# A change to a kernel

A Trainium2 kernel in raw Bass. Each change is traced through the code before it is run; then its result is given, and at the end why.

## The inputs

From the reference program:

~~~python
kernel_name = 'mk_hybrid_d1_jaxref_r8_d9f480'
~~~

The reference program's inputs, by name, type and shape:

~~~text
L0_attn_a_x: float32 [1, 2048, 128]
L0_attn_a_W_Q: float32 [128, 128]
L0_attn_a_W_K: float32 [128, 128]
L0_attn_a_W_V: float32 [128, 128]
L0_attn_a_W_O: float32 [128, 128]
L0_attn_b_w_qkv: float32 [384, 128]
L0_attn_b_w_out: float32 [128, 128]
L0_ffn_W_r: float32 [128, 128]
L0_ffn_W_k: float32 [128, 128]
L0_ffn_W_v: float32 [128, 128]
L0_ffn_mu_r: float32 [128]
L0_ffn_mu_k: float32 [128]
~~~

## The kernel

This version passes the check below. Parts that the changes do not touch are left out, as marked.

~~~python
from contextlib import ExitStack
import numpy as np
import concourse.bass as bass
# ... lines 4 to 14 stand in the diff
H = 16
HD = D // H
TILES = T // P
CH = 512
# ... lines 19 to 42 stand in the diff
            return ctx.enter_context(nc.sbuf_tensor(name, shape, dt))
# ... lines 44 to 56 stand in the diff
        w = sb("w", [P, N_W], F32)
        cs = sb("cs", [P, N_C], F32)
        cb = sb("cb", [P, N_B], BF16)
        stats = sb("stats", [P, NCH, TPC, 6], F32)
        mv = sb("mv", [P, NCH, TPC, 2], F32)
        veps = sb("veps", [P, NCH, TPC], F32)
        rstd = sb("rstd", [P, NCH, TPC], F32)
# ... lines 64 to 118 stand in the diff
        bq_psum, bk_psum, bv_psum, rot_parts_q, rot_parts_k, bv_ready, rot_ready, rot_last, feat_act, feat_ready, qft_psum, qft_ready, kv_psum, kv_ready = sems(
            "bq_psum bk_psum bv_psum rot_parts_q rot_parts_k bv_ready rot_ready rot_last feat_act feat_ready qft_psum qft_ready kv_psum kv_ready")
        n_psum, n_ready, nt_psum, nt_ready, y2_psum, y2_added = sems("n_psum n_ready nt_psum nt_ready y2_psum y2_added")
        ident = cs[:, C_ID:C_ID + P]
        block = ctx.enter_context(nc.Block())
        def kbs(c):
            return TPC * (c + 1)
# ... lines 126 to 134 left out
        def probs_slot(i):
            if i % 4 == 1:
                return x[:, :, :].rearrange("p t d -> p (t d)").rearrange("p (h q) -> p h q", h=4)
            k = (0, 0, 1, 2)[i % 4]
            return probs[:, k * 4 * CH:(k + 1) * 4 * CH].rearrange("p (h q) -> p h q", h=4)
        def at_least(eng, s, count):
            if count > 0:
                eng.wait_ge(s, count)
        def cols(n):
            return slice(CH * n, CH * (n + 1))
        def tiles(n):
            return slice(TPC * n, TPC * (n + 1))
        def ln_apply(engine, waits, l, n, dst):
            waits.wait_ge(ln_rstd[l], n + 1)
            for j in range(TPC):
                ins = engine.tensor_scalar(dst[:, P * j:P * (j + 1)], x[:, TPC * n + j, :], negmean[:, n, j:j + 1],
                                           rstd[:, n, j:j + 1], ALU.add, ALU.mult)
            ins.then_inc(xh_ready[l] if l != LN1 else ln1_ready[n], 1)
        def each(*stages):
            for stage in stages:
                for n in range(NCH):
                    stage(n)
# ... lines 157 to 163 left out
        def trail(first, second):
            for n in range(NCH + 1):
                if n < NCH:
                    first(n)
                if n:
                    second(n - 1)
        def low(n):
            return n
        def high(n):
            return 4 + n
        def key_blocks(c):
            full = [(kb, 0) for kb in range(TPC * c)]
            diagonal = [(TPC * c + j, P * j) for j in range(TPC)]
            if not full:
# ... lines 178 to 245 stand in the diff
            od = out.rearrange("(t p) d -> p t d", p=P)
            for n in range(NCH):
                sp.wait_ge(f_added, NCH + n + 1)
                sp.dma_start(od[:, tiles(n), :], x[:, tiles(n), :]).then_inc(stored, 16)
            sp.wait_ge(stored, 16 * NCH)
        @block.gpsimd
        def _(pool):
            nc.gpsimd.memset(neghalf[:], -0.5).then_inc(pool_ready, 1)
            nc.gpsimd.memset(vaug[:], 1.0).then_inc(pool_ready, 1)
# ... lines 255 to 258 left out
            def shift_of(l, n):
                rstd_of(l, n)
                pool.wait_ge(ln_rstd[l], n + 1)
                nc.gpsimd.tensor_tensor(shift_by[:, n], negmean[:, n], rstd[:, n], ALU.mult).then_inc(ln_shift[l], 1)
            def shift(f, n):
                pool.wait_ge(xt_ready[(LN2, LN4)[f]], n + 1)
                nc.gpsimd.tensor_scalar(prev_r[:, cols(n)], xt_f[:, cols(n)], omu[:, 0:1], 0.0, ALU.mult, ALU.add).then_inc(shifted, 1)
            def turned_qk(n):
# ... lines 267 to 283 stand in the diff
                turned_qk(n)
            each(lambda n: shift_of(LN4, n), lambda n: shift(1, n))
        @block.scalar
        def _(act):
            act.wait_ge(pool_ready, 1)
            nc.scalar.activation(warm[:, 0:1], neghalf[:, 0:1], ACT.Exp).then_inc(exp_done, 3)
# ... lines 290 to 315 stand in the diff
                    slot = probs_slot(i)
                    for u in range(2):
                        n = 2 * i + u
                        if u == 0:
                            act.wait_ge(pv_done, k0 + (i + 1))
                        act.wait_ge(s_done, k0 * 2 + n + 1)
                        b = 2 * score_buffer(c, n)
# ... lines 323 to 329 stand in the diff
                for j in range(TPC):
                    t = TPC * n + j
                    ins = nc.scalar.activation(xh[:, P * t:P * (t + 1)], x[:, t, :], ACT.Identity,
                                               bias=shift_by[:, n, j:j + 1], scale=rstd[:, n, j:j + 1])
                ins.then_inc(xh_ready[l], 1)
            def load_table(f):
                nc.scalar.activation(warm[:, 0:1], neghalf[:, 0:1], f)
            def relu(f, n):
                act.wait_ge(fk_psum, NCH * f + n + 1)
                nc.scalar.activation(relu_k[:, cols(n)], ps[:, high(n), :], ACT.Relu).then_inc(relu_ready, 1)
            def gate(f, n):
                act.wait_ge(fr_psum, NCH * f + n + 1)
                nc.scalar.activation(gate_r[:, cols(n)], ps[:, low(n), :], ACT.Sigmoid).then_inc(gate_ready, 1)
# ... lines 343 to 374 left out
        def _(dve):
            steps = [0]
            def then(ins):
                steps[0] += 1
                ins.then_inc(dve_step, 1)
                dve.wait_ge(dve_step, steps[0])
            def ln_stats(l, n):
# ... lines 382 to 384 left out
                for j in range(TPC):
                    dve.wait_ge(dve_step, steps[0] - TPC + 1 + j)
                    ins = nc.vector.bn_aggr(mv[:, n, j, :], stats[:, n, j, :])
                then(ins)
                nc.vector.tensor_scalar(negmean[:, n], mv[:, n, :, 0], -1.0, None, ALU.mult)
                nc.vector.tensor_scalar(veps[:, n], mv[:, n, :, 1], EPS, None, ALU.add).then_inc(ln_var[l], 1)
            def ln1_stats(n):
                dve.wait_ge(x_loaded[n], 16)
                ln_stats(LN1, n)
# ... lines 394 to 468 stand in the diff
                        continue
                    slot = probs_slot(i)[:, :, w0:w0 + P]
                    dve.wait_ge(exp_done, k0 * 2 + (3 + 2 * (i + 1)))
                    nc.vector.tensor_tensor(slot, slot, cs[:, C_TRI:C_TRI + P].unsqueeze(1).broadcast_to([P, 4, P]),
# ... lines 473 to 491 stand in the diff
            nc.vector.tensor_scalar(w_mu[:, 1], w[:, W_KK:W_KK + D], omu[:, 1:2], None, ALU.mult).then_inc(mu_ready, 1)
            normalize(NCH, 0)
            def add_y(n):
                dve.wait_ge(x_again[n], 16)
                dve.wait_ge(y_psum, n + 1)
                nc.vector.tensor_tensor(x[:, tiles(n), :], ps[:, high(n), :].rearrange("p (t d) -> p t d", t=TPC), x[:, tiles(n), :],
                                        ALU.add).then_inc(y_added, 1)
                dve.wait_ge(y_added, n + 1)
                ln_stats(LN2, n)
            def mix_r(f, n):
                dve.wait_ge(shifted, NCH * f + n + 1)
                nc.vector.scalar_tensor_tensor(mix_rt[:, cols(n)], xt_f[:, 1 + CH * n:1 + CH * (n + 1)], w[:, MU_R:MU_R + 1],
                                               prev_r[:, cols(n)], ALU.mult, ALU.add).then_inc(mixed, 1)
# ... lines 505 to 567 left out
        def _(pe):
            def turn(src, bank, done):
                for j in range(TPC):
                    ins = nc.tensor.transpose(ps[:, bank, P * j:P * (j + 1)], src[:, P * j:P * (j + 1)], ident)
                ins.then_inc(done, 1)
            def natural(bank, src, c0):
                for j in range(TPC):
                    ins = nc.tensor.matmul(ps[:, bank, P * j:P * (j + 1)], src[:, P * j:P * (j + 1)], w[:, c0:c0 + D],
                                           start=True, stop=True)
                return ins
            def turn_ln1(n):
                pe.wait_ge(ln1_ready[n], 1)
                at_least(pe, xt_ready[LN1], n)
                turn(xh_a[:, cols(n)], 0, xt_psum[LN1])
# ... lines 582 to 678 stand in the diff
            def group(c, g, nxt):
                for i in range(2, kbs(c)):
                    score(c, g, i, 0)
                    weigh(c, g, i - 2)
# ... lines 683 to 689 stand in the diff
                        score(*nxt, j, 0)
                    weigh(c, g, kbs(c) - 2 + j)
# ... lines 692 to 708 stand in the diff
            def turn_att(n):
                stage((o_norm, G * (n + 1) + 2), (exp_done, 3 + 2 * kbs_before(NCH)))
                for j in range(TPC):
                    for g in range(G):
                        a = P * (1 + G * n + g) + 32 * j
                        ins = nc.tensor.matmul(ps[32 * g:32 * (g + 1), low(n), P * j:P * (j + 1)], att[:, a:a + 32], ident,
                                               start=True, stop=True)
                ins.then_inc(att_psum, 1)
            def project(n):
                stage((att_ready, n + 1), (o_norm, G * NCH + 2) if n == NCH - 1 else (ot_ready, G * NCH + 1))
                natural(high(n), att_t[:, cols(n)], W_O).then_inc(y_psum, 1)
# ... lines 720 to 722 left out
            def mix_k_in(f, n):
                stage((xt_ready[(LN2, LN4)[f]], n + 1), ((y_added, y2_added)[f], n + 1))
                pe.wait_ge(mu_ready, 1)
                for i in range(2):
                    ins = nc.tensor.matmul(ps[:, high(n), :], w_mu[:, i], xt_f[:, CH * n + 1 - i:CH * (n + 1) + 1 - i],
                                           start=(i == 0), stop=(i == 1))
                ins.then_inc(fk_psum, 1)
            def mix_r_in(f, n):
                stage((mixed, NCH * f + n + 1), (xt_ready[(LN2, LN4)[f]], n + 1))
                ins = natural(low(n), mix_rt[:, cols(n)], W_R)
# ... lines 733 to 803 left out
            keep_clock(4, low(NCH - 1))
            in_turn(but_first(turn_ln4), lambda n: mix_k_in(1, n), lambda n: mix_rv(1, n))
# ... lines 806 to 818 stand in the diff
    ang = np.arange(T, dtype=f)[:, None] * inv[None, :]
    cos, sin = np.cos(ang), np.sin(ang)
    cos, sin = np.concatenate([cos, cos], 1), np.concatenate([-sin, sin], 1)
    for base, tab, s in ((C_CQ, cos, HD ** -0.5), (C_SQ, sin, HD ** -0.5), (C_CK, cos, 1.0), (C_SK, sin, 1.0)):
        c[:, base:base + TILES * HD] = (tab * f(s)).reshape(TILES, P, HD).transpose(1, 0, 2).reshape(P, -1)
# ... lines 824 to 855 stand in the diff
        + [np.asarray(L0_ffn_mu_r)[:, None], np.asarray(L0_ffn_mu_k)[:, None]], axis=1)
    consts, consts_b, krows, qrows = constants()
# ... lines 858 to 867 left out
~~~

## The check

Each version is built for the chip and then run in the instruction-level simulator with its race detector on. The run must end, and the outputs must be finite and agree with the reference within bounds. A version can fail by a data race, a semaphore race, a deadlock, NaN or inf, wrong values, a read of memory that it has not written, or a refusal by the build. The simulator fills memory that was never written with NaN and refuses most reads of bytes that still belong to an earlier tile.

## Change 1, to the kernel above

~~~diff
--- before.py
+++ after.py
@@ -4,11 +4,11 @@
 from concourse import mybir
 F32 = mybir.dt.float32
 BF16 = mybir.dt.bfloat16
+F32R = mybir.dt.float32r
 I32 = mybir.dt.int32
 ALU = mybir.AluOpType
 ACT = mybir.ActivationFunctionType
 AX = mybir.AxisListType
-RMAX = bass.bass_isa.ReduceOp.max
 P = 128
 T = 2048
 D = 128
@@ -19,24 +19,27 @@
 NCH = T // CH
 TPC = CH // P
 G = H // 4
+PAIRS = H // 2
 EPS = 1e-5
-PARTS = 3
-PAIR_ROWS = PARTS * PARTS * HD
-POS_ROWS = 12
-SHIFT_ROW = 96
-ROWS = SHIFT_ROW + PARTS
-CONST_ROWS = ROWS - PAIR_ROWS
-SHIFT = 32.0
+HALVES = 2
+PROD_ROWS = HALVES * HALVES * HD
+POS_ROWS = 4
+SHIFT_ROW = PROD_ROWS + POS_ROWS
+ROWS = SHIFT_ROW + HALVES
+CONST_ROWS = ROWS - PROD_ROWS
+SIDE = 64
 BOUND = 30.0
 V1 = HD + 1
 WARM_UP = 2
 W_Q, W_K, W_V, W_O, W_R, W_KK, W_VV, W_QKV, W_OUT, MU_R, MU_K = (
     0, 128, 256, 384, 512, 640, 768, 896, 1280, 1408, 1409)
 N_W = 1410
-C_ID, C_TRI, C_BLK, C_HM, C_CQ, C_SQ, C_CK, C_SK = 0, 128, 256, 384, 400, 528, 656, 784
-N_C = 912
-B_ID, B_TRI, B_HN = 0, 128, 256
-N_B = 288
+W_FIRST = W_O
+C_ID, C_SAME, C_TRI, C_BLK, C_HM, C_CQ, C_SQ, C_CK, C_SK = 0, 128, 256, 384, 512, 528, 656, 784, 912
+N_C = 1040
+C_FIRST = C_TRI
+B_ID, B_TRI = 0, 128
+N_B = 256
 def program(nc, x_in, w_in, c_in, cb_in, krow_in, qrow_in, out):
     with ExitStack() as ctx:
         def sb(name, shape, dt):
@@ -44,13 +47,9 @@
         def sem(name):
             return ctx.enter_context(nc.semaphore(name))
         ps = ctx.enter_context(nc.psum_tensor("ps", [P, 8, CH], F32))
-        kk = sb("kk", [P, H * T], BF16)
-        qq = sb("qq", [P, H * T], BF16)
         probs = sb("probs", [P, 3 * 4 * CH], F32)
         x = sb("x", [P, TILES, D], F32)
         vaug = sb("vaug", [P, TILES, H * V1], F32)
-        vgrp_area = sb("vgrp_area", [P, 2 * CH], F32)
-        vgrp = vgrp_area[:, 0:TILES * 4 * V1].rearrange("p (t v) -> p t v", t=TILES)
         ot = sb("ot", [P, CH], F32)
         o_inv = sb("o_inv", [P, 4 * TPC], F32)
         att = sb("att", [P, (1 + NCH * G) * TPC * 4 * HD], F32)
@@ -64,55 +63,61 @@
         negmean = sb("negmean", [P, NCH, TPC], F32)
         shift_by = sb("shift_by", [P, NCH, TPC], F32)
         neghalf = sb("neghalf", [P, TPC], F32)
-        norms = sb("norms", [P, 2], F32)
-        norms_all = sb("norms_all", [P, 2], F32)
+        gram = sb("gram", [P, 3, P], F32)
+        fourth = sb("fourth", [P, 1], F32)
+        largest = sb("largest", [1, 1], F32)
         flag = sb("flag", [1, 1], I32)
         warm = sb("warm", [P, 2], F32)
         negmax = sb("negmax", [P, H * TILES], F32)
-        nmp = sb("nmp", [P, 2, PARTS, P], BF16)
         omu = sb("omu", [P, 2], F32)
         rden = sb("rden", [P, TILES * H], F32)
+        parts_last = sb("parts_last", [P, 2, HALVES, CH], F32)
+        with ExitStack() as rows:
+            def row_tensor(name):
+                return rows.enter_context(nc.sbuf_tensor(name, [P, PAIRS, CH], F32R))
+            qr = [row_tensor(f"qr{n}") for n in range(NCH)]
+            kr = [row_tensor(f"kr{n}") for n in range(NCH - 1)]
+            with nc.sbuf_tensor("parts_mid", [P, 2, 2, HALVES, CH], F32) as parts_mid:
+                pass
+            kr.append(row_tensor(f"kr{NCH - 1}"))
+        parts = [probs[:, 2 * T:3 * T].rearrange("p (s i t) -> p s i t", s=2, i=HALVES), parts_mid[:, 0], parts_mid[:, 1], parts_last]
+        scr = sb("scr", [P, 16 * T], F32)
         xt_a = probs[:, 0:T]
         xh_a = probs[:, T:2 * T]
-        res = probs[:, 2 * T:3 * T].rearrange("p (b s n) -> p b s n", b=2, s=2)
-        sq = vgrp_area[:, 0:2 * CH].bitcast(BF16).rearrange("p (b s n) -> p b s n", b=2, s=2)
-        qparts, kparts = (a[:, H * CH * (NCH - 1):][:, 0:NCH * PARTS * CH].rearrange("p (n j t) -> p n j t", n=NCH, j=PARTS)
-                          for a in (qq, kk))
-        kk32 = kk[:, :].bitcast(F32)
-        qq32 = qq[:, :].bitcast(F32)
-        area = [kk32[:, T * i:T * (i + 1)] for i in range(8)] + [qq32[:, T * i:T * (i + 1)] for i in range(5)]
+        area = [scr[:, T * i:T * (i + 1)] for i in range(13)]
         (att_t, xh, prev_r, prev_k, mix_rt, mix_k, relu_k, kact, gate_r, spare, xt_b, q_tmp, qft) = area
         k_rot, k_exp, k_relu, k_feat = gate_r, spare, relu_k, kact
         q_rot, q_exp, q_relu, q_feat = prev_r, prev_k, mix_rt, mix_k
         heads_out = mix_k
         k_tmp = att_t
-        xt_f = qq32[:, 5 * T:6 * T + 1]
-        vb = qq32[:, 6 * T + 8:6 * T + 8 + TILES * (D + 1)].rearrange("p (t n) -> p t n", t=TILES)
-        kvb = qq32[:, 7 * T + CH:7 * T + CH + D + H]
-        w_mu = qq32[:, 7 * T + 2 * CH:7 * T + 2 * CH + 2 * D].rearrange("p (i n) -> p i n", i=2)
-        nmt = probs[:, 0:4 * P].rearrange("p (a b q) -> p a b q", a=2, b=2)
-        qs = nc.dram_tensor("qs", [NCH, PARTS, HD, H, CH], BF16, kind="Internal").ap()
-        ks = nc.dram_tensor("ks", [NCH, PARTS, HD, H, CH], BF16, kind="Internal").ap()
-        ms = nc.dram_tensor("ms", [2, P, PARTS, P], BF16, kind="Internal").ap()
+        xt_f = scr[:, 13 * T:14 * T + 1]
+        vb = scr[:, 14 * T + 8:14 * T + 8 + TILES * (D + 1)].rearrange("p (t n) -> p t n", t=TILES)
+        kvb = scr[:, 15 * T + CH:15 * T + CH + D + H]
+        w_mu = scr[:, 15 * T + 2 * CH:15 * T + 2 * CH + 2 * D].rearrange("p (i n) -> p i n", i=2)
+        nmt = probs[:, 0:2 * P].rearrange("p (a q) -> p a q", a=2)
+        nmp = probs[:, 2 * P:6 * P].rearrange("p (a i q) -> p a i q", a=2, i=HALVES)
+        kc = nc.dram_tensor("kc", [NCH, 2, CONST_ROWS, PAIRS, CH], F32, kind="Internal").ap()
+        qc = nc.dram_tensor("qc", [NCH, 2, CONST_ROWS, PAIRS, CH], F32, kind="Internal").ap()
+        ms = nc.dram_tensor("ms", [2, P, HALVES, P], F32, kind="Internal").ap()
         def sems(names):
             return [sem(s) for s in names.split()]
         x_loaded = [sem(f"x_loaded{n}") for n in range(NCH)]
         x_again = [sem(f"x_again{n}") for n in range(NCH)]
-        qk_loaded = [sem(f"qk_loaded{n}") for n in range(NCH)]
+        rows_loaded = [sem(f"rows_loaded{n}") for n in range(NCH)]
+        const_copied = [sem(f"const_copied{n}") for n in range(NCH)]
         const_loaded = [sem(f"const_loaded{n}") for n in range(NCH)]
-        first_loaded = sem("first_loaded")
-        w_loaded, c_loaded, cb_loaded, stored = sems("w_loaded c_loaded cb_loaded stored")
-        parts_out = [sem(f"parts_out{n}") for n in range(NCH)]
+        w_loaded, w_rest, c_loaded, c_rest, cb_loaded, stored = sems("w_loaded w_rest c_loaded c_rest cb_loaded stored")
         ln1_ready = [sem(f"ln1_ready{n}") for n in range(NCH)]
         pool_ready, dve_step = sems("pool_ready dve_step")
         ln_var, ln_rstd, ln_shift, xh_ready, xt_psum, xt_ready = (
             [sem(f"{s}{i}") for i in range(4)] for s in ("ln_var", "ln_rstd", "ln_shift", "xh_ready", "xt_psum", "xt_ready"))
-        qk_psum, v_psum, hi_ready, res_ready, mid_ready, parts_ready, v_ready = sems(
-            "qk_psum v_psum hi_ready res_ready mid_ready parts_ready v_ready")
-        norm_psum, squares, bound_ready, all_max, flag_ready, g_scores, g_max, g_turned, g_parts, g_stored, g_rows, g_step = sems(
-            "norm_psum squares bound_ready all_max flag_ready g_scores g_max g_turned g_parts g_stored g_rows g_step")
-        s_done, exp_done, mask_done, pv_done, v_staged, ot_ready, o_turned, o_recip, o_norm = sems(
-            "s_done exp_done mask_done pv_done v_staged ot_ready o_turned o_recip o_norm")
+        qk_psum, v_psum, hi_ready, parts_ready, v_ready = sems("qk_psum v_psum hi_ready parts_ready v_ready")
+        gram_psum, gram_ready, turns_psum, fourth_ready, bound_psum, flag_ready = sems(
+            "gram_psum gram_ready turns_psum fourth_ready bound_psum flag_ready")
+        g_scores, g_max, g_turned, g_parts, g_stored, g_rows, g_step = sems(
+            "g_scores g_max g_turned g_parts g_stored g_rows g_step")
+        s_done, exp_done, mask_done, pv_done, ot_ready, o_turned, o_recip, o_norm = sems(
+            "s_done exp_done mask_done pv_done ot_ready o_turned o_recip o_norm")
         att_psum, att_ready, y_psum, y_added = sems("att_psum att_ready y_psum y_added")
         mu_ready, shifted, mixed, fk_psum, fr_psum, relu_ready, gate_ready, kact_ready, fv_psum, f_added = sems(
             "mu_ready shifted mixed fk_psum fr_psum relu_ready gate_ready kact_ready fv_psum f_added")
@@ -178,68 +183,67 @@
                 return diagonal
             order = [b for pair in zip(full[:TPC - 1], diagonal) for b in pair]
             return order + diagonal[TPC - 1:] + full[TPC - 1:]
-        def first_part(c):
-            return kbs(c) // 2
-        def runs(c, part):
-            order, half = [kb for kb, _ in key_blocks(c)], first_part(c)
-            found = []
-            for kb in sorted((order[:half], order[half:])[part]):
-                if found and found[-1][1] == kb:
-                    found[-1][1] = kb + 1
-                else:
-                    found.append([kb, kb + 1])
-            return found
         def masked(c, i):
             return sum(kb >= TPC * c for kb, _ in key_blocks(c)[:i + 1])
         LN1, LN2, LN3, LN4 = range(4)
-        QK_LOADS = 16 * (PARTS + 1)
-        CONST_LOADS = 16 * 2
+        ROW_LOADS = 16 * 2 * 2 * HALVES * HALVES
+        CONST_LOADS = 16 * 2 * 2
         @block.sync
         def _(sp):
             xd = x_in.rearrange("(t p) d -> p t d", p=P)
-            for n in range(NCH):
+            def load_x(n):
                 sp.dma_start(x[:, tiles(n), :], xd[:, tiles(n), :]).then_inc(x_loaded[n], 16)
-                if n == 0:
-                    sp.dma_start(cs[:, :], c_in).then_inc(c_loaded, 16)
-                if n == 1:
-                    sp.dma_start(w[:, :], w_in).then_inc(w_loaded, 16)
+            def copy_constants(n):
+                sp.dma_start(kc[n].rearrange("s r j t -> (s r) (j t)"), krow_in[n]).then_inc(const_copied[n], 16)
+                sp.dma_start(qc[n].rearrange("s r j t -> (s r) (j t)"), qrow_in[n]).then_inc(const_copied[n], 16)
+            def constant_rows(n):
+                sp.wait_ge(const_copied[n], 32)
+                for s in range(2):
+                    a = SIDE * s + PROD_ROWS
+                    sp.dma_start(kr[n][a:a + CONST_ROWS, :, :].bitcast(F32), kc[n, s]).then_inc(const_loaded[n], 16)
+                    sp.dma_start(qr[n][a:a + CONST_ROWS, :, :].bitcast(F32), qc[n, s]).then_inc(const_loaded[n], 16)
+            def product_rows(n):
+                for m, (dst, order) in enumerate(((qr, (0, 0, 1, 1)), (kr, (0, 1, 0, 1)))):
+                    sp.wait_ge(parts_ready, 2 * n + m + 1)
+                    for r, i in enumerate(order):
+                        for s in range(2):
+                            a = SIDE * s + HD * r
+                            sp.dma_start(dst[n][a:a + HD, :, :].bitcast(F32),
+                                         parts[n][SIDE * s:SIDE * (s + 1), m, i, :]).then_inc(rows_loaded[n], 16)
+            load_x(0)
+            sp.dma_start(cs[:, 0:C_FIRST], c_in[:, 0:C_FIRST]).then_inc(c_loaded, 16)
+            sp.dma_start(w[:, 0:W_FIRST], w_in[:, 0:W_FIRST]).then_inc(w_loaded, 16)
+            load_x(1)
+            copy_constants(0)
+            load_x(2)
+            load_x(3)
+            for n in range(1, NCH):
+                copy_constants(n)
+            constant_rows(0)
+            product_rows(0)
+            sp.dma_start(cs[:, C_FIRST:N_C], c_in[:, C_FIRST:N_C]).then_inc(c_rest, 16)
+            sp.dma_start(w[:, W_FIRST:N_W], w_in[:, W_FIRST:N_W]).then_inc(w_rest, 16)
             sp.dma_start(cb[:, :], cb_in.bitcast(BF16)).then_inc(cb_loaded, 16)
-            block_cols = H * CH
-            def constant_rows(n):
-                a, b = block_cols * n, block_cols * (n + 1)
-                sp.dma_start(kk[PAIR_ROWS:ROWS, a:b], krow_in.bitcast(BF16)[:, a:b]).then_inc(const_loaded[n], 16)
-                sp.dma_start(qq[PAIR_ROWS:ROWS, a:b], qrow_in.bitcast(BF16)[:, a:b]).then_inc(const_loaded[n], 16)
-            def parts_to_dram(n):
-                sp.wait_ge(parts_ready, 2 * n + 1)
-                sp.dma_start(qs[n].rearrange("j d h t -> (d h) j t"), qparts[:, n]).then_inc(parts_out[n], 16)
-                sp.wait_ge(parts_ready, 2 * n + 2)
-                sp.dma_start(ks[n].rearrange("j d h t -> (d h) j t"), kparts[:, n]).then_inc(parts_out[n], 16)
-            def rows_from_dram(n, h0, h1, done):
-                sp.wait_ge(parts_out[n], 32)
-                a, size = block_cols * n + h0 * CH, (h1 - h0) * CH
-                q_part = qs[n, :, :, h0:h1].rearrange("j d h t -> (j d) (h t)").unsqueeze(0).broadcast_to([PARTS, PARTS * HD, size])
-                sp.dma_start(qq[0:PAIR_ROWS, a:a + size], q_part).then_inc(done, 16)
-                for i in range(PARTS):
-                    r = PARTS * HD * i
-                    k_part = ks[n, i, :, h0:h1].rearrange("d h t -> d (h t)").unsqueeze(0).broadcast_to([PARTS, HD, size])
-                    sp.dma_start(kk[r:r + PARTS * HD, a:a + size], k_part).then_inc(done, 16)
-            for n in range(NCH - 1):
+            for n in range(1, NCH - 1):
+                product_rows(n)
                 constant_rows(n)
-            parts_to_dram(0)
-            rows_from_dram(0, 0, 4, first_loaded)
-            rows_from_dram(0, 4, H, qk_loaded[0])
-            for n in range(1, NCH):
-                parts_to_dram(n)
-            for n in range(1, NCH):
-                rows_from_dram(n, 0, H, qk_loaded[n])
+            for n in range(1, NCH - 1):
+                sp.wait_ge(rows_loaded[n], ROW_LOADS)
+            product_rows(NCH - 1)
             constant_rows(NCH - 1)
             sp.wait_ge(flag_ready, 1)
             small = sp.value_load(flag[0:1, 0:1], min_val=0, max_val=1)
             with sp.If(small == 0):
+                for n in range(NCH):
+                    sp.wait_ge(const_loaded[n], CONST_LOADS)
                 sp.wait_ge(g_parts, 2)
-                sp.dma_start(ms.rearrange("a p j q -> p a (j q)"), nmp[:, :, :, :].rearrange("p a j q -> p a (j q)")).then_inc(g_stored, 16)
+                sp.dma_start(ms.rearrange("a p i q -> p a (i q)"), nmp.rearrange("p a i q -> p a (i q)")).then_inc(g_stored, 16)
                 sp.wait_ge(g_stored, 16)
-                sp.dma_start(qq[SHIFT_ROW:ROWS, :].rearrange("j (r q) -> j r q", q=P), ms.rearrange("a p j q -> j (a p) q")).then_inc(g_rows, 16)
+                for s in range(2):
+                    a = SIDE * s + SHIFT_ROW
+                    for n in range(NCH):
+                        sp.dma_start(qr[n][a:a + HALVES, :, :].bitcast(F32).rearrange("i j (b q) -> i (j b) q", q=P),
+                                     ms[s, 32 * n:32 * (n + 1)].rearrange("p i q -> i p q")).then_inc(g_rows, 16)
             sp.wait_ge(pv_done, 4 + kbs_before(NCH) - 2)
             for n in range(NCH):
                 sp.dma_start(x[:, tiles(n), :], xd[:, tiles(n), :]).then_inc(x_again[n], 16)
@@ -267,17 +271,10 @@
                 for s, (a, b) in enumerate(((q_rot, q_tmp), (k_rot, k_tmp))):
                     pool.wait_ge((rot_parts_q, rot_parts_k)[s], n + 1)
                     nc.gpsimd.tensor_tensor(a[:, cols(n)], a[:, cols(n)], b[:, cols(n)], ALU.add).then_inc(rot_ready, 1)
-            def middle_parts(n):
-                for s, pt in ((0, qparts), (1, kparts)):
-                    pool.wait_ge(res_ready, 2 * n + s + 1)
-                    nc.gpsimd.tensor_scalar(pt[:, n, 1], res[:, n % 2, s], 1.0, 0.0, ALU.mult, ALU.add).then_inc(mid_ready, 1)
             for n in range(NCH):
                 rstd_of(LN1, n)
                 if n % 2:
                     ln_apply(nc.gpsimd, pool, LN1, n, xh_a[:, cols(n)])
-            each(middle_parts)
-            pool.wait_ge(bound_ready, 1)
-            nc.gpsimd.partition_all_reduce(norms_all[:], norms[:], P, RMAX).then_inc(all_max, 1)
             each(lambda n: shift_of(LN2, n), lambda n: shift(0, n))
             each(lambda n: shift_of(LN3, n))
             for n in range(NCH - 1):
@@ -290,26 +287,24 @@
             def turned(psum, ready, n, bank, dst):
                 act.wait_ge(psum, n + 1)
                 nc.scalar.copy(dst, ps[:, bank, :]).then_inc(ready, 1)
-            def take_part(n, s):
-                at_least(act, norm_psum, n - 1)
-                pt, scale, b = ((qparts, float(HD) ** -0.5), (kparts, 1.0))[s] + (4 + 2 * s + n % 2,)
+            def take_high(n, s):
                 act.wait_ge(qk_psum, 2 * n + s + 1)
-                nc.scalar.activation(pt[:, n, 0], ps[:, b, :], ACT.Copy, scale=scale)
-                nc.scalar.activation(sq[:, n % 2, s], ps[:, b, :], ACT.Square, scale=scale).then_inc(hi_ready, 1)
+                nc.scalar.activation(parts[n][:, s, 0, :].bitcast(F32R), ps[:, 4 + 2 * s + n % 2, :], ACT.Copy,
+                                     scale=(float(HD) ** -0.5, 1.0)[s]).then_inc(hi_ready, 1)
             def take_values(n):
                 act.wait_ge(v_psum, n + 1)
                 act.wait_ge(pool_ready, 2)
                 nc.scalar.copy(vaug[:, tiles(n), 0:H * V1].rearrange("p t (h v) -> p t h v", h=H)[:, :, :, 0:HD],
-                               ps[:, n % 2, :].rearrange("p (t h v) -> p t h v", t=TPC, h=H)).then_inc(v_ready, 1)
+                               ps[:, 2 + n % 2, :].rearrange("p (t h v) -> p t h v", t=TPC, h=H)).then_inc(v_ready, 1)
             def take_xt(n):
                 turned(xt_psum[LN1], xt_ready[LN1], n, 0, xt_a[:, cols(n)])
             take_xt(0)
             for n in range(NCH):
-                take_part(n, 0)
+                take_high(n, 0)
                 if n + 1 < NCH:
                     take_xt(n + 1)
-                take_part(n, 1)
-            each(take_values)
+                take_high(n, 1)
+                take_values(n)
             def exps(c, g):
                 k0 = g * kbs(c) + kbs_before(c)
                 for i, (kb, w0) in enumerate(key_blocks(c)):
@@ -323,7 +318,7 @@
                         nc.scalar.activation(slot[:, 2 * u:2 * u + 2, w0:CH], ps[:, b:b + 2, w0:CH],
                                              ACT.Exp).then_inc(exp_done, 1)
             for c in range(NCH):
-                with act.Fori(0, G) as g:
+                for g in range(G):
                     exps(c, g)
             def ln_act(l, n):
                 act.wait_ge(ln_shift[l], n + 1)
@@ -394,75 +389,65 @@
             def ln1_apply(n):
                 if n % 2 == 0:
                     ln_apply(nc.vector, dve, LN1, n, xh_a[:, cols(n)])
-            def split(n):
-                for s, (pt, scale) in enumerate(((qparts, float(HD) ** -0.5), (kparts, 1.0))):
-                    dve.wait_ge(hi_ready, 2 * n + s + 1)
-                    if n >= 2:
-                        dve.wait_ge(parts_ready, 2 * (n - 2) + s + 1)
-                        dve.wait_ge(mid_ready, 2 * (n - 2) + s + 1)
-                    nc.vector.scalar_tensor_tensor(res[:, n % 2, s], ps[:, 4 + 2 * s + n % 2, :], scale, pt[:, n, 0],
-                                                   ALU.mult, ALU.subtract).then_inc(res_ready, 1)
-            def low_parts(n):
-                for s, pt in enumerate((qparts, kparts)):
-                    dve.wait_ge(mid_ready, 2 * n + s + 1)
-                    nc.vector.tensor_tensor(pt[:, n, 2], res[:, n % 2, s], pt[:, n, 1], ALU.subtract).then_inc(parts_ready, 1)
-            trail(ln1_stats, ln1_apply)
-            for n in range(NCH - 1):
-                split(n)
-                low_parts(n)
-            split(NCH - 1)
-            def stage_values(c, g, part):
-                for a, b in runs(c, part):
-                    ins = nc.vector.tensor_copy(vgrp[:, a:b, :], vaug[:, a:b, bass.ds(g * (4 * V1), 4 * V1)])
-                ins.then_inc(v_staged, 1)
-            dve.wait_ge(norm_psum, NCH)
-            nc.vector.tensor_reduce(norms[:, :], ps[:, 2:4, :], AX.X, ALU.max).then_inc(bound_ready, 1)
-            dve.wait_ge(all_max, 1)
-            nc.vector.tensor_scalar(flag[0:1, 0:1], norms_all[0:1, 0:1], norms_all[0:1, 1:2], BOUND ** 2,
-                                    ALU.mult, ALU.is_le).then_inc(flag_ready, 1)
-            low_parts(NCH - 1)
-            dve.wait_ge(w_loaded, 16)
-            nc.vector.tensor_scalar(omu[:, :], w[:, MU_R:MU_K + 1], -1.0, 1.0, ALU.mult, ALU.add)
+            def low_half(n, s):
+                dve.wait_ge(hi_ready, 2 * n + s + 1)
+                nc.vector.scalar_tensor_tensor(parts[n][:, s, 1, :], ps[:, 4 + 2 * s + n % 2, :], (float(HD) ** -0.5, 1.0)[s],
+                                               parts[n][:, s, 0, :], ALU.mult, ALU.subtract).then_inc(parts_ready, 1)
+            def bound():
+                dve.wait_ge(gram_psum, 1)
+                for i in range(2):
+                    ins = nc.vector.tensor_tensor(gram[:, i, :], ps[:, 1, P * i:P * (i + 1)], cs[:, C_SAME:C_SAME + P], ALU.mult)
+                ins.then_inc(gram_ready, 1)
+                dve.wait_ge(turns_psum, 1)
+                then(nc.vector.tensor_copy(gram[:, 2, :], ps[:, 1, 0:P]))
+                then(nc.vector.tensor_tensor(gram[:, 2, :], ps[:, 1, P:2 * P], gram[:, 2, :], ALU.mult))
+                nc.vector.tensor_reduce(fourth[:, :], gram[:, 2, :], AX.X, ALU.add).then_inc(fourth_ready, 1)
+                dve.wait_ge(bound_psum, 1)
+                then(nc.vector.tensor_reduce(largest[:, :], ps[0:1, 1, 0:P], AX.X, ALU.max))
+                nc.vector.tensor_scalar(flag[0:1, 0:1], largest[:, :], (BOUND * float(HD) ** 0.5 / D) ** 4, None,
+                                        ALU.is_le).then_inc(flag_ready, 1)
             nc.vector.memset(ot[:], 1.0).then_inc(ot_ready, 1)
             nc.vector.memset(o_inv[:], 1.0).then_inc(o_norm, 1)
-            dve.wait_ge(ot_ready, 1)
-            dve.wait_ge(o_norm, 1)
-            dve.wait_ge(v_ready, NCH)
-            stage_values(0, 0, 0)
-            stage_values(0, 0, 1)
+            ln1_stats(0)
+            ln1_stats(1)
+            ln1_apply(0)
+            for n in range(NCH):
+                low_half(n, 0)
+                low_half(n, 1)
+                if n + 2 < NCH:
+                    ln1_stats(n + 2)
+                    ln1_apply(n + 2)
+                if n == 0:
+                    bound()
+            dve.wait_ge(w_rest, 16)
+            nc.vector.tensor_scalar(omu[:, :], w[:, MU_R:MU_K + 1], -1.0, 1.0, ALU.mult, ALU.add)
             dve.wait_ge(flag_ready, 1)
             small = dve.value_load(flag[0:1, 0:1], min_val=0, max_val=1)
             with dve.If(small == 0):
                 nc.vector.memset(warm[:, 1:2], 0.0).then_inc(g_max, 2)
                 for qb in range(TILES):
-                    with dve.Fori(0, H // 2) as hp:
-                        for i in range(2):
-                            dve.wait_ge(g_scores, hp * 2 + (H * qb + i + 1))
-                            row = qb // TPC * (H * TPC) + i * TPC + qb % TPC
-                            nc.vector.tensor_reduce(negmax[:, bass.ds(hp * (2 * TPC) + row, 1)],
-                                                    ps[:, 4 * i:4 * i + 4, :].rearrange("p b n -> p (b n)")[:, 0:(qb + 1) * P],
-                                                    AX.X, ALU.max, negate=True).then_inc(g_max, 1)
+                    for h in range(H):
+                        dve.wait_ge(g_scores, H * qb + h + 1)
+                        column = P * (h % 2) + 32 * (qb // TPC) + TPC * (h // 2) + qb % TPC
+                        nc.vector.tensor_reduce(negmax[:, column:column + 1],
+                                                ps[:, 4 * (h % 2):4 * (h % 2) + 4, :].rearrange("p b n -> p (b n)")[:, 0:(qb + 1) * P],
+                                                AX.X, ALU.max, negate=True).then_inc(g_max, 1)
                 for a in range(2):
                     dve.wait_ge(g_turned, a + 1)
-                    n1, n2, n3 = (nmp[:, a, j, :] for j in range(PARTS))
-                    full, rest = nmt[:, a, 0, :], nmt[:, a, 1, :]
-                    nc.vector.tensor_copy(full, ps[:, a, 0:P]).then_inc(g_step, 1)
-                    dve.wait_ge(g_step, 4 * a + 1)
-                    nc.vector.tensor_copy(n1, full).then_inc(g_step, 1)
-                    dve.wait_ge(g_step, 4 * a + 2)
-                    nc.vector.tensor_tensor(rest, full, n1, ALU.subtract).then_inc(g_step, 1)
-                    dve.wait_ge(g_step, 4 * a + 3)
-                    nc.vector.tensor_copy(n2, rest).then_inc(g_step, 1)
-                    dve.wait_ge(g_step, 4 * a + 4)
-                    nc.vector.tensor_tensor(n3, rest, n2, ALU.subtract).then_inc(g_parts, 1)
+                    nc.vector.tensor_copy(nmt[:, a, :], ps[:, a, 0:P]).then_inc(g_step, 1)
+                    dve.wait_ge(g_step, 2 * a + 1)
+                    nc.vector.tensor_copy(nmp[:, a, 0, :].bitcast(F32R), nmt[:, a, :]).then_inc(g_step, 1)
+                    dve.wait_ge(g_step, 2 * a + 2)
+                    nc.vector.tensor_tensor(nmp[:, a, 1, :], nmt[:, a, :], nmp[:, a, 0, :], ALU.subtract).then_inc(g_parts, 1)
             def normalize(c, g):
-                dve.wait_ge(o_turned, g + (G * c + 1))
+                dve.wait_ge(o_turned, G * c + g + 1)
                 sums = ps[:, 7, :].rearrange("p (a r) -> p a r", r=32)
                 nc.vector.reciprocal(o_inv[:], sums[:, :, HD]).then_inc(o_recip, 1)
-                dve.wait_ge(o_recip, g + (G * c + 1))
-                nc.vector.tensor_tensor(att[:, bass.ds(g * P + G * c * P, P)].rearrange("p (a v) -> p a v", v=HD), sums[:, :, 0:HD],
+                dve.wait_ge(o_recip, G * c + g + 1)
+                a = P * (G * c + g)
+                nc.vector.tensor_tensor(att[:, a:a + P].rearrange("p (a v) -> p a v", v=HD), sums[:, :, 0:HD],
                                         o_inv[:].unsqueeze(2).broadcast_to([P, 4 * TPC, HD]), ALU.mult).then_inc(o_norm, 1)
-            def group(c, g, nxt):
+            def group(c, g):
                 k0 = g * kbs(c) + kbs_before(c)
                 for i, (kb, w0) in enumerate(key_blocks(c)):
                     if kb < TPC * c:
@@ -473,19 +458,12 @@
                                             ALU.min).then_inc(mask_done, 1)
                     if masked(c, i) == 3:
                         normalize(c, g)
-                if nxt is not None and nxt[0] == c:
-                    dve.wait_ge(pv_done, k0 + (4 + first_part(c)))
-                    stage_values(*nxt, 0)
                 dve.wait_ge(pv_done, k0 + (4 + kbs(c)))
                 nc.vector.tensor_copy(ot[:], ps[:, 6, :]).then_inc(ot_ready, 1)
-                if nxt is not None:
-                    if nxt[0] != c:
-                        stage_values(*nxt, 0)
-                    stage_values(*nxt, 1)
+            dve.wait_ge(c_rest, 16)
             for c in range(NCH):
-                with dve.Fori(0, G - 1) as g:
-                    group(c, g, (c, g + 1))
-                group(c, G - 1, (c + 1, 0) if c + 1 < NCH else None)
+                for g in range(G):
+                    group(c, g)
             nc.vector.memset(vb[:, :, D:D + 1], 1.0)
             nc.vector.memset(xt_f[:, 0:1], 0.0)
             nc.vector.tensor_scalar(w_mu[:, 0], w[:, W_KK:W_KK + D], w[:, MU_K:MU_K + 1], None, ALU.mult)
@@ -582,97 +560,96 @@
             def query_or_key(n, s):
                 pe.wait_ge(xt_ready[LN1], n + 1)
                 if n >= 2:
-                    pe.wait_ge(res_ready, 2 * (n - 2) + s + 1)
+                    pe.wait_ge(parts_ready, 2 * (n - 2) + s + 1)
                 nc.tensor.matmul(ps[:, 4 + 2 * s + n % 2, :], w[:, (W_Q, W_K)[s]:(W_Q, W_K)[s] + D], xt_a[:, cols(n)],
                                  start=True, stop=True).then_inc(qk_psum, 1)
             def values(n):
                 at_least(pe, v_ready, n - 1)
-                natural(n % 2, xt_a[:, cols(n)], W_V).then_inc(v_psum, 1)
+                natural(2 + n % 2, xt_a[:, cols(n)], W_V).then_inc(v_psum, 1)
+            def gram_products():
+                for i, c0 in enumerate((W_Q, W_K)):
+                    ins = nc.tensor.matmul(ps[:, 1, P * i:P * (i + 1)], w[:, c0:c0 + D], w[:, c0:c0 + D], start=True, stop=True)
+                ins.then_inc(gram_psum, 1)
+            def fourth_powers():
+                pe.wait_ge(gram_ready, 1)
+                for i in range(2):
+                    ins = nc.tensor.matmul(ps[:, 1, P * i:P * (i + 1)], gram[:, i, :], gram[:, 1 - i, :], start=True, stop=True)
+                ins.then_inc(turns_psum, 1)
+            def sum_of_heads():
+                pe.wait_ge(fourth_ready, 1)
+                nc.tensor.matmul(ps[0:1, 1, 0:P], fourth[:, :], cs[:, C_SAME:C_SAME + P], start=True, stop=True).then_inc(bound_psum, 1)
             pe.wait_ge(c_loaded, 16)
             nc.tensor.transpose(ps[:, 7, 0:P], ident, ident).then_inc(pv_done, 4)
+            pe.wait_ge(w_loaded, 16)
+            gram_products()
             for _ in range(WARM_UP):
-                nc.tensor.matmul(ps[:, 7, :], ident, cs[:, 0:CH], start=True, stop=True)
-            pe.wait_ge(w_loaded, 16)
+                nc.tensor.matmul(ps[:, 7, 0:W_FIRST], ident, w[:, 0:W_FIRST], start=True, stop=True)
             def wait_rows(n):
                 pe.wait_ge(const_loaded[n], CONST_LOADS)
-                pe.wait_ge(qk_loaded[n], QK_LOADS)
-            def square_norms(n):
-                pe.wait_ge(hi_ready, 2 * n + 2)
-                for s in range(2):
-                    ins = nc.tensor.matmul(ps[32 * n:32 * (n + 1), 2 + s, :], cb[:, B_HN:B_HN + 32], sq[:, n % 2, s],
-                                           start=True, stop=True)
-                ins.then_inc(norm_psum, 1)
+                pe.wait_ge(rows_loaded[n], ROW_LOADS)
             turn_ln1(0)
             for n in range(NCH):
                 query_or_key(n, 0)
                 if n + 1 < NCH:
                     turn_ln1(n + 1)
                 query_or_key(n, 1)
-                if n == 0:
-                    pe.wait_ge(cb_loaded, 16)
-                else:
-                    square_norms(n - 1)
-            values(0)
-            values(1)
-            square_norms(NCH - 1)
-            values(2)
-            values(3)
+                values(n)
+                if n == 1:
+                    fourth_powers()
+                if n == 2:
+                    sum_of_heads()
             pe.wait_ge(flag_ready, 1)
             small = pe.value_load(flag[0:1, 0:1], min_val=0, max_val=1)
             with pe.If(small == 0):
                 pe.wait_ge(v_ready, NCH)
-                pe.wait_ge(first_loaded, QK_LOADS)
+                pe.wait_ge(parts_ready, 2 * NCH)
+                pe.wait_ge(cb_loaded, 16)
                 for n in range(NCH):
                     wait_rows(n)
                 for qb in range(TILES):
-                    with pe.Fori(0, H // 2) as hp:
-                        for i in range(2):
-                            head = hp * (2 * CH) + i * CH
-                            pe.wait_ge(g_max, hp * 2 + (H * qb + i + 1))
-                            for k0 in range(0, (qb + 1) * P, CH):
-                                k1 = min(k0 + CH, (qb + 1) * P)
-                                bank = 4 * i + k0 // CH
-                                ins = nc.tensor.matmul(ps[:, bank, 0:k1 - k0],
-                                                       qq[0:SHIFT_ROW, bass.ds(head + (H * CH * (qb // TPC) + P * (qb % TPC)), P)],
-                                                       kk[0:SHIFT_ROW, bass.ds(head + H * k0, k1 - k0)],
-                                                       start=True, stop=True)
-                            ins = nc.tensor.matmul(ps[:, bank, k1 - k0 - P:k1 - k0], cb[:, B_ID:B_ID + P], cb[:, B_TRI:B_TRI + P],
-                                                   start=False, stop=True, skip_group_check=True)
-                            ins.then_inc(g_scores, 1)
+                    for h in range(H):
+                        a, j = SIDE * (h % 2), h // 2
+                        pe.wait_ge(g_max, H * qb + h + 1)
+                        for k0 in range(0, (qb + 1) * P, CH):
+                            k1 = min(k0 + CH, (qb + 1) * P)
+                            bank = 4 * (h % 2) + k0 // CH
+                            nc.tensor.matmul(ps[:, bank, 0:k1 - k0],
+                                             qr[qb // TPC][a:a + SHIFT_ROW, j, P * (qb % TPC):P * (qb % TPC + 1)],
+                                             kr[k0 // CH][a:a + SHIFT_ROW, j, 0:k1 - k0], start=True, stop=True)
+                        nc.tensor.matmul(ps[:, bank, k1 - k0 - P:k1 - k0], cb[:, B_ID:B_ID + P], cb[:, B_TRI:B_TRI + P],
+                                         start=False, stop=True, skip_group_check=True).then_inc(g_scores, 1)
                 pe.wait_ge(g_max, H * TILES + 2)
                 for a in range(2):
                     nc.tensor.transpose(ps[:, a, 0:P], negmax[:, P * a:P * (a + 1)], ident).then_inc(g_turned, 1)
                 pe.wait_ge(g_parts, 2)
-                pe.wait_ge(g_rows, 16)
+                pe.wait_ge(g_rows, 16 * 2 * NCH)
             def score(c, g, i, u):
                 kb, w0 = key_blocks(c)[i]
                 k0 = g * kbs(c) + kbs_before(c)
                 n = 2 * i + u
                 pe.wait_ge(exp_done, k0 * 2 + (n - back(c, n) + 4))
                 for v in range(2):
-                    head = g * (4 * CH) + (2 * u + v) * CH
+                    a, j = SIDE * v, 2 * g + u
                     ins = nc.tensor.matmul(ps[:, 2 * score_buffer(c, n) + v, w0:CH],
-                                           kk[0:ROWS, bass.ds(head + (H * CH * (kb // TPC) + P * (kb % TPC)), P)],
-                                           qq[0:ROWS, bass.ds(head + (H * CH * c + w0), CH - w0)], start=True, stop=True)
+                                           kr[kb // TPC][a:a + ROWS, j, P * (kb % TPC):P * (kb % TPC + 1)],
+                                           qr[c][a:a + ROWS, j, w0:CH], start=True, stop=True)
                 ins.then_inc(s_done, 1)
             def weigh(c, g, i):
                 kb, w0 = key_blocks(c)[i]
                 k0 = g * kbs(c) + kbs_before(c)
                 if i == 0:
-                    pe.wait_ge(v_staged, g * 2 + (2 * G * c + 1))
-                    pe.wait_ge(ot_ready, g + (G * c + 1))
-                if i == first_part(c):
-                    pe.wait_ge(v_staged, g * 2 + (2 * G * c + 2))
+                    pe.wait_ge(ot_ready, G * c + g + 1)
                 pe.wait_ge(exp_done, k0 * 2 + (3 + 2 * (i + 1)))
                 if kb >= TPC * c:
-                    pe.wait_ge(mask_done, g * TPC + (TPC * G * c + masked(c, i)))
+                    pe.wait_ge(mask_done, TPC * (G * c + g) + masked(c, i))
                 for v in range(4):
-                    ins = nc.tensor.matmul(ps[32 * v:32 * v + V1, 6, w0:CH], vgrp[:, kb, V1 * v:V1 * (v + 1)], probs_slot(i)[:, v, w0:CH],
+                    h = 4 * g + v
+                    ins = nc.tensor.matmul(ps[32 * v:32 * v + V1, 6, w0:CH], vaug[:, kb, V1 * h:V1 * (h + 1)], probs_slot(i)[:, v, w0:CH],
                                            start=(i == 0), stop=(c == 0 or i == kbs(c) - 1), skip_group_check=True)
                 ins.then_inc(pv_done, 1)
             def turn_sums(c, g):
-                pe.wait_ge(ot_ready, g + (G * c + 1))
-                pe.wait_ge(o_norm, g + (G * c + 1))
+                pe.wait_ge(ot_ready, G * c + g + 1)
+                pe.wait_ge(o_norm, G * c + g + 1)
                 for j in range(TPC):
                     ins = nc.tensor.transpose(ps[:, 7, P * j:P * (j + 1)], ot[:, P * j:P * (j + 1)], ident)
                 ins.then_inc(o_turned, 1)
@@ -683,7 +660,7 @@
                     score(c, g, i, 1)
                     if i == 2:
                         turn_sums(c, g)
-                if nxt is not None and (c == 0 or nxt[0] != c):
+                if nxt is not None and nxt[0] != c:
                     wait_rows(nxt[0])
                 for j in range(2):
                     if nxt is not None:
@@ -692,17 +669,14 @@
                     if nxt is not None:
                         score(*nxt, j, 1)
             pe.wait_ge(v_ready, NCH)
-            pe.wait_ge(res_ready, 2 * NCH)
-            pe.wait_ge(bound_ready, 1)
-            pe.wait_ge(const_loaded[0], CONST_LOADS)
-            pe.wait_ge(first_loaded, QK_LOADS)
+            pe.wait_ge(parts_ready, 2 * NCH)
+            wait_rows(0)
             for i in range(2):
                 for u in range(2):
                     score(0, 0, i, u)
             for c in range(NCH):
-                with pe.Fori(0, G - 1) as g:
-                    group(c, g, (c, g + 1))
-                group(c, G - 1, (c + 1, 0) if c + 1 < NCH else None)
+                for g in range(G):
+                    group(c, g, (c, g + 1) if g + 1 < G else (c + 1, 0) if c + 1 < NCH else None)
             def stage(ready, free):
                 for s, count in (ready, free):
                     at_least(pe, s, count)
@@ -806,13 +780,14 @@
 def constants():
     f = np.float32
     def high(a):
-        return (np.ascontiguousarray(a, f).view(np.uint32) & np.uint32(0xFFFF0000)).view(f)
+        return (np.ascontiguousarray(a, f).view(np.uint32) & np.uint32(0xFFFFF000)).view(f)
     def bits(a):
         return (np.ascontiguousarray(a, f).view(np.uint32) >> np.uint32(16)).astype(np.uint16)
     c = np.zeros((P, N_C), f)
     c[:, C_ID:C_ID + P] = np.eye(P)
     k, q = np.arange(P)[:, None], np.arange(P)[None, :]
     c[:, C_TRI:C_TRI + P] = np.where(k <= q, f(3e38), f(0))
+    c[:, C_SAME:C_SAME + P] = (k // SIDE == q // SIDE) & (k % PAIRS == q % PAIRS)
     c[:, C_BLK:C_BLK + P] = k // HD == q // HD
     c[:, C_HM:C_HM + H] = k // HD == np.arange(H)[None, :]
     inv = (1.0 / f(10000.0) ** (np.arange(0, HD, 2, dtype=f) / f(HD))).astype(f)
@@ -824,32 +799,21 @@
     cb = np.zeros((P, N_B), f)
     cb[:, B_ID:B_ID + P] = np.eye(P)
     cb[:, B_TRI:B_TRI + P] = np.where(q > k, -1e30, 0.0)
-    cb[:, B_HN:B_HN + H] = k % H == np.arange(H)[None, :]
     slopes = (f(1.0) / f(256.0) ** ((np.arange(H, dtype=f) + f(1)) / f(H))).astype(f)
-    parts, rest = [], slopes
-    for _ in range(PARTS):
-        part = high(rest)
-        parts.append(part)
-        rest = rest - part
-    pos = np.arange(T)
-    hi, lo = pos // P * P, pos % P
-    krows, qrows = np.zeros((CONST_ROWS, H, T), f), np.zeros((CONST_ROWS, H, T), f)
-    for j, part in enumerate(parts):
-        r = 4 * j
-        krows[r], qrows[r] = hi[None, :], part[:, None]
-        krows[r + 1], qrows[r + 1] = part[:, None], -hi[None, :]
-        krows[r + 2], qrows[r + 2] = lo[None, :], part[:, None]
-        krows[r + 3], qrows[r + 3] = part[:, None], -lo[None, :]
-    krows[SHIFT_ROW - PAIR_ROWS:] = 1.0
-    qrows[SHIFT_ROW - PAIR_ROWS] = -SHIFT
-    krows, qrows = (r.reshape(CONST_ROWS, H, NCH, CH).transpose(0, 2, 1, 3).reshape(CONST_ROWS, H * T) for r in (krows, qrows))
-    return c, bits(cb), bits(krows), bits(qrows)
+    slope_high = high(slopes)
+    slope_low = slopes - slope_high
+    pos, one = np.arange(T, dtype=f)[None, :], np.ones((H, T), f)
+    krows = np.stack([one * pos, one * slope_high[:, None], one * pos, one * slope_low[:, None], one, one])
+    qrows = np.stack([one * slope_high[:, None], -one * pos, one * slope_low[:, None], -one * pos, 0 * one, 0 * one])
+    krows, qrows = (r.reshape(CONST_ROWS, PAIRS, 2, NCH, CH).transpose(3, 2, 0, 1, 4).reshape(NCH, 2 * CONST_ROWS, PAIRS * CH)
+                    for r in (krows, qrows))
+    return c, bits(cb), np.ascontiguousarray(krows), np.ascontiguousarray(qrows)
 def kernel(L0_attn_a_x, L0_attn_a_W_Q, L0_attn_a_W_K, L0_attn_a_W_V, L0_attn_a_W_O, L0_attn_b_w_qkv, L0_attn_b_w_out,
            L0_ffn_W_r, L0_ffn_W_k, L0_ffn_W_v, L0_ffn_mu_r, L0_ffn_mu_k):
     import concourse.bacc as bacc
     from concourse.bass_utils import run_bass_kernel_spmd
     nc = bacc.Bacc("TRN2", target_bir_lowering=False, num_devices=1)
-    w_q, w_k = (np.asarray(m).reshape(H, HD, D).transpose(1, 0, 2).reshape(D, D) for m in (L0_attn_a_W_Q, L0_attn_a_W_K))
+    w_q, w_k = (np.asarray(m).reshape(PAIRS, 2, HD, D).transpose(1, 2, 0, 3).reshape(D, D) for m in (L0_attn_a_W_Q, L0_attn_a_W_K))
     weights = np.concatenate(
         [np.asarray(m).T for m in (w_q, w_k, L0_attn_a_W_V, L0_attn_a_W_O, L0_ffn_W_r, L0_ffn_W_k,
                                    L0_ffn_W_v, L0_attn_b_w_qkv, L0_attn_b_w_out)]
~~~

### Trace

1. Hunks in order.
 - Constants: three bf16 parts become two fp32r halves. PROD_ROWS = 2·2·8 = 32, SHIFT_ROW = 36, ROWS = 38, CONST_ROWS = 6, SIDE = 64. cs is split at C_FIRST and w at W_FIRST.
 - Tensors: `kk`, `qq`, `vgrp` go. `qr`, `kr`, `parts_mid`, `parts_last`, `scr`, `gram`, `fourth`, `largest` come. Aliases move from `qq32`/`kk32` to `scr`.
 - Semaphores: `rows_loaded`, `const_copied`, `w_rest`, `c_rest` and the gram chain (`gram_psum` to `bound_psum`) come. `res_ready`, `mid_ready`, `norm_psum`, `v_staged` go.
 - Sync queue: loads reordered; `copy_constants`, `product_rows` added, `constant_rows` rewritten.
 - Pool: middle parts and the all-reduce removed.
 - ScalarE: `take_high`; `take_values` moved into the loop, on banks 2 and 3.
 - VectorE: `low_half`, `bound()`, a new interleaving of `ln1_stats`/`ln1_apply`; staging removed; loops unrolled.
 - TensorE: `gram_products`, `fourth_powers`, `sum_of_heads` on bank 1; `values` inside the loop; scores from 38 rows at partition 0 or 64; weights from `vaug`.
 - Host: constants and weight order rewritten.

2. Space, per partition: `probs` 24576, `x` 8192, `vaug` 9216, `ot` 2048, `att` 8704, `w` 5640, `cs` 4160, `parts_last` 8192, `gram` 1536, `negmax` and `rden` 2048, small ones about 1.4 KiB: about 75.7 KB. The rows are 8·16384 = 131072, and `scr` (16·2048·4 = 131072) lies over them. The total of about 206.8 KB is under the roughly 208 KiB (212992 B) that the Trainium skill gives as usable in its SBUF page.

3. Does kr[3] overwrite `parts_mid` too early? Both take 16384 bytes in the same place, and `parts_mid` holds chunks 1 and 2. Before `product_rows(NCH - 1)` the sync queue runs `sp.wait_ge(rows_loaded[n], ROW_LOADS)` for n = 1 and 2. Each chunk has 2·4·2 = 16 DMAs, 256 increments, and ROW_LOADS = 16·2·2·2·2 = 256. `constant_rows(3)` follows on the same queue. That overlay is ordered.

4. Row layout: the host's `transpose(1, 2, 0, 3)` puts weight row s·64 + d·8 + j in place, so 64 source partitions flatten as (d, j, t), as does `dst[n][a:a + HD, :, :]`. Head 2j+s reads side s, pair j; `score` uses a = SIDE·v, j = 2g+u, head 4g+2u+v. Consistent. The last row is 64+38 = 102, inside 128, and the two sides write banks b and b+1. CONST_LOADS = 64 against four DMAs of 16.

5. Bank 1 as memory: `gram_products` writes columns 0:256, VectorE reads after `gram_psum`, `fourth_powers` overwrites after `gram_ready`, and `sum_of_heads` after `fourth_ready`. Each access is ordered by a semaphore. Values sit in banks 2 and 3, apart from bank 0's transposes, so no bank is shared there by two engines unsynchronised.

6. Question: can the waits in that chain be met, given where VectorE and TensorE stand in their own streams? VectorE's program is
 `ln1_stats(0)`, `ln1_stats(1)`, `ln1_apply(0)`, then at n = 0: `low_half(0, 0)`, `low_half(0, 1)`, `ln1_stats(2)`, `ln1_apply(2)`, `bound()`.
 Only at n = 1 come `low_half(1, 0)`, `low_half(1, 1)`, `ln1_stats(3)`. So chunk 3's statistics lie behind the whole of `bound()`, which contains `dve.wait_ge(gram_psum, 1)`, `dve.wait_ge(turns_psum, 1)` and `dve.wait_ge(bound_psum, 1)`.

7. TensorE's first trips. Before the loop, `gram_products()` gives `gram_psum` = 1.
 - n = 0: `turn_ln1(0)` was done before the loop; then `query_or_key(0, 0)`, `turn_ln1(1)`, `query_or_key(0, 1)`, `values(0)`. Chunk 1 is applied by Pool after `ln1_stats(1)`, available.
 - n = 1: `turn_ln1(2)` needs `ln1_ready[2]`, given by VectorE's `ln1_apply(2)` before `bound()`. `values(1)` waits for nothing new. `fourth_powers()` waits `gram_ready`, already given inside `bound()`, and yields `turns_psum` = 1. VectorE moves on to `fourth_ready` and then stops at `dve.wait_ge(bound_psum, 1)`.
 - n = 2: `query_or_key(2, 0)` waits `parts_ready` ≥ 1, given by `low_half(0, 0)`. Next, since 3 < 4, `turn_ln1(3)` runs `pe.wait_ge(ln1_ready[3], 1)`. `sum_of_heads()`, the only incrementer of `bound_psum`, comes after it, behind `query_or_key(2, 1)` and `values(2)`.

8. Who raises `ln1_ready[3]`? 3 is odd, so Pool: `if n % 2: ln_apply(nc.gpsimd, pool, LN1, n, ...)`, after `rstd_of(LN1, 3)`, with `waits.wait_ge(ln_rstd[l], n + 1)`, i.e. 4. The body of `rstd_of` is left out. The value it turns into rstd comes from `veps[:, 3]`, written with `.then_inc(ln_var[l], 1)` in `ln_stats`, and the printed producer of that for chunk 3 is `ln1_stats(3)` on VectorE.
 The cycle is: VectorE at `bound_psum` → TensorE's `sum_of_heads`, behind `ln1_ready[3]` → Pool, behind the fourth `ln_var` → VectorE's `ln1_stats(3)`, behind `bound_psum`.

9. Could another engine break the cycle? ScalarE only feeds `xt_ready`, `hi_ready` and `v_ready`. The sync queue touches none of `ln1_ready`, `ln_var` or `bound_psum`. Waits on one engine's stream are taken in program order, so VectorE cannot reach `ln1_stats(3)` past the wait. The `small` branch lies later, after `flag_ready`, so input values do not matter.

10. Other places, briefly. `omu` waits `w_rest`; the mask waits `c_rest`; the slow path waits `cb_loaded`. The DMAs into fp32r rows use `.bitcast(F32)`, so no cast falls on the sync queue. The Trainium skill does not say whether fp32r operands filled this way meet a builder check; nothing printed points to a refusal.

11. Weighing: layout, counts, overlays and space close by printed lines. The cycle of steps 6 to 8 holds on every schedule, before any attention score is formed; its one unseen link is the Pool's wait for `ln_var`, which the passing order needs. The forecast is a deadlock in the LN1 phase, with VectorE at `bound_psum` and TensorE at `ln1_ready[3]`.

Verdict before the run: it deadlocks (chance of passing: 3 in 100).

### Result

The version deadlocked.

~~~text
DeadlockException: Deadlock detected!
simulate(): machine quiescent with 31 timeline(s) still parked — deadlock:
  core 0 I-1396: parked on SemWait { wait: SyncWait { sync_type: semaphore, id: 165, ant_name: Some("bound_psum"), wait_mode: sem_ge_imm, wait_value: Some(1), wait_reg: None }, receive_overhead_ns: 7 }
  core 0 I-223: parked on SemWait { wait: SyncWait { sync_type: semaphore, id: 132, ant_name: Some("ln_var0"), wait_mode: sem_ge_imm, wait_value: Some(4), wait_reg: None }, receive_overhead_ns: 35 }
[cut]
~~~

## Trying a fix

Steps 6 to 8 found it: `bound_psum` at 1 is VectorE inside `bound()`, `ln_var0` at 4 is the wait for `ln1_stats(3)`, likely Pool's; the rest is cut. One repair is to run `ln1_stats(3)` first; moving `bound()` one trip later keeps TensorE's order.

~~~diff
--- before.py
+++ after.py
@@ -418,5 +418,5 @@
                     ln1_stats(n + 2)
                     ln1_apply(n + 2)
-                if n == 0:
+                if n == 1:
                     bound()
             dve.wait_ge(w_rest, 16)
~~~

`ln1_stats(3)` now precedes `bound()`, so `turn_ln1(3)` and then `sum_of_heads()` can run. The new prerequisite, `low_half(1, 1)`, needs `hi_ready` 4, fed by `query_or_key(1, 1)`, which stands before `fourth_powers()`; no cycle arises there. Trip 2 of TensorE asks at most `parts_ready` 2, already given. Counts and space stay unchanged. The remaining risk is a race or wrong values in the attention code, which the deadlock kept from running. Chance of passing: 88 in 100.

The patched version produced NaN or inf.

~~~text
NonfiniteError: dt.float32@ps_set:[[4096, 128], [1, 1024]]_acted has 3 nonfinite elements, 0.002288818359375%
~~~

### A second try, on top of the first

The deadlock is gone; a fault that it hid now shows. The message counts 3 nonfinite elements in an activation over 1024 `ps` columns: two banks, as in `exps`. On a diagonal block the exponent is taken before the mask, so a future key adds up to 127 times the slope. Head 0's slope is 256^(-1/16) = 0.7071: distance 127 gives 89.8 (one element), 126 gives 89.1 (two), 125 gives 88.4. fp32 exp overflows near 88.7, so with small products exactly 3 overflow. The change dropped `SHIFT = 32.0` and made its row `0 * one`. With 32 restored, the worst fast exponent is 89.8 + 30 - 32 = 87.8; the common factor cancels in `normalize`. The `small == 0` branch replaces that row, so its `nmt` copy takes the same offset.

~~~diff
--- before.py
+++ after.py
@@ -29,4 +29,5 @@
 CONST_ROWS = ROWS - PROD_ROWS
 SIDE = 64
+SHIFT = 32.0
 BOUND = 30.0
 V1 = HD + 1
@@ -435,5 +436,5 @@
                 for a in range(2):
                     dve.wait_ge(g_turned, a + 1)
-                    nc.vector.tensor_copy(nmt[:, a, :], ps[:, a, 0:P]).then_inc(g_step, 1)
+                    nc.vector.tensor_scalar(nmt[:, a, :], ps[:, a, 0:P], -SHIFT, None, ALU.add).then_inc(g_step, 1)
                     dve.wait_ge(g_step, 2 * a + 1)
                     nc.vector.tensor_copy(nmp[:, a, 0, :].bitcast(F32R), nmt[:, a, :]).then_inc(g_step, 1)
@@ -805,5 +806,5 @@
     pos, one = np.arange(T, dtype=f)[None, :], np.ones((H, T), f)
     krows = np.stack([one * pos, one * slope_high[:, None], one * pos, one * slope_low[:, None], one, one])
-    qrows = np.stack([one * slope_high[:, None], -one * pos, one * slope_low[:, None], -one * pos, 0 * one, 0 * one])
+    qrows = np.stack([one * slope_high[:, None], -one * pos, one * slope_low[:, None], -one * pos, -SHIFT * one, 0 * one])
     krows, qrows = (r.reshape(CONST_ROWS, PAIRS, 2, NCH, CH).transpose(3, 2, 0, 1, 4).reshape(NCH, 2 * CONST_ROWS, PAIRS * CH)
                     for r in (krows, qrows))
~~~

Row `SHIFT_ROW` of the keys is one, so every fast score falls by exactly 32, a value that survives the fp32r rounding. The smallest own-key score is then about -62, still well inside fp32, so the sums stay nonzero. No count, tensor size or wait changes. In the `small == 0` branch the offset lowers exponents but bounds nothing by itself. The remaining risk is a further fault in later phases that no run has reached. Chance of passing: 84 in 100.

The patched version passed the check.

The run confirms the moved `bound()` and the restored offset together; no chip ran it. Both faults are cured, with one removed constant restored. At n = 1 VectorE now waits through TensorE's trip 2 before `low_half(2, 0)`. No output shows the `small == 0` branch taken, so the `nmt` line is unproven, and the exponents of that branch may still overflow. "likely Pool's" guessed at the left-out `rstd_of` body.

## Why change 1 failed

For the deadlock the deciding rule is that each engine takes its waits in program order, and three streams here form a cycle. The version before the change ran its norm reduction after `trail(ln1_stats, ln1_apply)`, so all four statistics preceded it. The code, with the message supporting the left-out body, implies that a chip would hang too, though no chip run is shown.

The second fault has another rule: a mask applied after an exponential does not protect the exponential, so under this check every masked entry must stay in range as well. Before the change the constant row held `-SHIFT` on the fast path, which left room for the position bias of future keys. By plain arithmetic `ALU.min` against 0 would clear an inf at those entries; the check refuses the nonfinite result earlier, and no run shows what a chip's output would be.

The trace in hindsight. The forecast of a deadlock was right, and by the real cause: steps 6 to 8 decide it. Step 8's link through the left-out body of `rstd_of` was an inference, which the message supports.

The trace missed the overflow that the deadlock hid. Step 1 lists the new constants without noting that `SHIFT = 32.0` went, and step 11's checks of layout, counts, overlays and space do not cover the range of the scores.

Two slips elsewhere. Step 4: "The last row is 64+38 = 102"; the slice ends at 102, so the last row is 101. Step 9: "ScalarE only feeds `xt_ready`, `hi_ready` and `v_ready`"; its stream also increments `exp_done` by 3 at the warm-up. Neither touches the cycle.

Step 10's doubt whether fp32r rows meet a builder check is settled for the build: the failing version reached the simulator, and the patched version passed.

To carry over. When a chain of cross-engine handshakes is placed inside a pipelined loop, check for each wait that everything the other engine must do before its increment, including waits on later chunks, does not depend on work this engine issues after the wait. When a constant offset is dropped ahead of an exponential, bound the entries that are masked only afterwards too.
